# Rework of the reciprocal square root, the top-2 expert choice and the final combine-and-store stage of an AdaLN attention plus mixture-of-experts kernel

A Trainium2 kernel in raw Bass, reviewed for correctness before it was run.

## The reference

~~~python
import numpy as np
import jax
import jax.numpy as jnp
def _softmax(x, axis=-1):
    return jax.nn.softmax(x, axis=axis)
def _gelu(x):
    return jax.nn.gelu(x, approximate=True)
def _silu(x):
    return jax.nn.silu(x)
def _sigmoid(x):
    return jax.nn.sigmoid(x)
def _layernorm(x, axis=-1, eps=1e-05):
    m = jnp.mean(x, axis=axis, keepdims=True)
    v = jnp.var(x, axis=axis, keepdims=True)
    return (x - m) / jnp.sqrt(v + eps)
def _scatter_add(tgt, idx, src, axis=0):
    return tgt.at[idx].add(src)
def _segment_sum(src, seg, n):
    return jax.ops.segment_sum(src, seg, n)
kernel_name = 'mk_adaln_d1_jaxref_r8_8e65b1'
def setup_inputs(seed: int=0):
    np.random.seed(seed)
    _w = jnp.asarray
    def _L0_attn_setup():
        import jax, jax.numpy as jnp
        import numpy as np
        B, N, D, H = (4, 512, 128, 16)
        HD = D // H
        EPS_NORM = 1e-12
        EPS_LN = 1e-05
        def _silu(x):
            return x * jax.nn.sigmoid(x)
        def _simple_gla(q, k, v, f):
            qT = jnp.moveaxis(q, 1, 0)
            kT = jnp.moveaxis(k, 1, 0)
            vT = jnp.moveaxis(v, 1, 0)
            fT = jnp.moveaxis(f, 1, 0)
            def step(S, inp):
                qt, kt, vt, ft = inp
                S = jnp.exp(ft)[..., None, None] * S + kt[..., :, None] * vt[..., None, :]
                o = jnp.einsum('bhk,bhkv->bhv', qt, S)
                return (S, o)
            S0 = jnp.zeros((q.shape[0], q.shape[2], q.shape[3], v.shape[3]), q.dtype)
            _, o = jax.lax.scan(step, S0, (qT, kT, vT, fT))
            return jnp.moveaxis(o, 0, 1)
        key = jax.random.key(seed)
        ks = jax.random.split(key, 9)
        s = 0.02
        return {'x': jax.random.normal(ks[0], (B, N, D), jnp.float32), 'Wq': jax.random.normal(ks[1], (D, D), jnp.float32) * s, 'Wk': jax.random.normal(ks[2], (D, D), jnp.float32) * s, 'Wv': jax.random.normal(ks[3], (D, D), jnp.float32) * s, 'Wf': jax.random.normal(ks[4], (H, D), jnp.float32) * s, 'Wg1': jax.random.normal(ks[5], (HD, D), jnp.float32) * s, 'Wg2': jax.random.normal(ks[6], (D, HD), jnp.float32) * s, 'ln_w': jnp.ones((D,), jnp.float32), 'Wo': jax.random.normal(ks[7], (D, D), jnp.float32) * s}
    _L0_attn_in = _L0_attn_setup()
    def _L0_ffn_setup():
        import jax, jax.numpy as jnp
        import numpy as np
        B, S, DIM = (2, 256, 128)
        HID = 256
        E, NSH, TOPK = (8, 2, 2)
        def _ffn(x, w1, w2, w3):
            return jax.nn.silu(x @ w1.T) * (x @ w3.T) @ w2.T
        key = jax.random.key(seed)
        ks = jax.random.split(key, 8)
        sc = 0.02
        return {'x': jax.random.normal(ks[0], (B, S, DIM), jnp.float32), 'router_w': jax.random.normal(ks[1], (E, DIM), jnp.float32) * sc, 'expert_bias': jnp.zeros((E,), jnp.float32), 'w1': jax.random.normal(ks[2], (E, HID, DIM), jnp.float32) * sc, 'w3': jax.random.normal(ks[3], (E, HID, DIM), jnp.float32) * sc, 'w2': jax.random.normal(ks[4], (E, DIM, HID), jnp.float32) * sc, 'sw1': jax.random.normal(ks[5], (NSH, HID, DIM), jnp.float32) * sc, 'sw3': jax.random.normal(ks[6], (NSH, HID, DIM), jnp.float32) * sc, 'sw2': jax.random.normal(ks[7], (NSH, DIM, HID), jnp.float32) * sc}
    _L0_ffn_in = _L0_ffn_setup()
    _L0_c = _w((lambda *s: np.random.randn(*s).astype(np.float32) * 0.05)(4, 128))
    _L0_wmod = _w((lambda *s: np.random.randn(*s).astype(np.float32) * 0.05)(128, 6 * 128) * 128 ** (-0.5))
    _d = {'L0_attn_x': _L0_attn_in['x'], 'L0_attn_Wq': _L0_attn_in['Wq'], 'L0_attn_Wk': _L0_attn_in['Wk'], 'L0_attn_Wv': _L0_attn_in['Wv'], 'L0_attn_Wf': _L0_attn_in['Wf'], 'L0_attn_Wg1': _L0_attn_in['Wg1'], 'L0_attn_Wg2': _L0_attn_in['Wg2'], 'L0_attn_ln_w': _L0_attn_in['ln_w'], 'L0_attn_Wo': _L0_attn_in['Wo'], 'L0_ffn_router_w': _L0_ffn_in['router_w'], 'L0_ffn_expert_bias': _L0_ffn_in['expert_bias'], 'L0_ffn_w1': _L0_ffn_in['w1'], 'L0_ffn_w3': _L0_ffn_in['w3'], 'L0_ffn_w2': _L0_ffn_in['w2'], 'L0_ffn_sw1': _L0_ffn_in['sw1'], 'L0_ffn_sw3': _L0_ffn_in['sw3'], 'L0_ffn_sw2': _L0_ffn_in['sw2'], 'L0_c': _L0_c, 'L0_wmod': _L0_wmod}
    _x0 = _d['L0_attn_x']
    _d['L0_attn_x'] = jax.random.normal(jax.random.fold_in(jax.random.key(seed), 1), (4, 1024, 128), dtype=_x0.dtype)
    del _x0
    return _d
def reference(L0_attn_x, L0_attn_Wq, L0_attn_Wk, L0_attn_Wv, L0_attn_Wf, L0_attn_Wg1, L0_attn_Wg2, L0_attn_ln_w, L0_attn_Wo, L0_ffn_router_w, L0_ffn_expert_bias, L0_ffn_w1, L0_ffn_w3, L0_ffn_w2, L0_ffn_sw1, L0_ffn_sw3, L0_ffn_sw2, L0_c, L0_wmod):
    def _L0_attn_ref(x, Wq, Wk, Wv, Wf, Wg1, Wg2, ln_w, Wo):
        import jax, jax.numpy as jnp
        import numpy as np
        B, N, D, H = (4, 512, 128, 16)
        HD = D // H
        EPS_NORM = 1e-12
        EPS_LN = 1e-05
        def _silu(x):
            return x * jax.nn.sigmoid(x)
        def _simple_gla(q, k, v, f):
            qT = jnp.moveaxis(q, 1, 0)
            kT = jnp.moveaxis(k, 1, 0)
            vT = jnp.moveaxis(v, 1, 0)
            fT = jnp.moveaxis(f, 1, 0)
            def step(S, inp):
                qt, kt, vt, ft = inp
                S = jnp.exp(ft)[..., None, None] * S + kt[..., :, None] * vt[..., None, :]
                o = jnp.einsum('bhk,bhkv->bhv', qt, S)
                return (S, o)
            S0 = jnp.zeros((q.shape[0], q.shape[2], q.shape[3], v.shape[3]), q.dtype)
            _, o = jax.lax.scan(step, S0, (qT, kT, vT, fT))
            return jnp.moveaxis(o, 0, 1)
        b, n, d = x.shape
        q = _silu(x @ Wq.T).reshape(b, n, H, HD)
        k = _silu(x @ Wk.T).reshape(b, n, H, HD)
        v = _silu(x @ Wv.T).reshape(b, n, H, HD)
        f = jax.nn.log_sigmoid(x @ Wf.T)
        k = k / jnp.maximum(jnp.linalg.norm(k, axis=-1, keepdims=True), EPS_NORM)
        o = _simple_gla(q, k, v, f).reshape(b, n, d)
        gate = jax.nn.sigmoid(x @ Wg1.T @ Wg2.T)
        o = o * gate
        mu = jnp.mean(o, axis=-1, keepdims=True)
        xc = o - mu
        var = jnp.mean(xc * xc, axis=-1, keepdims=True)
        o = xc / jnp.sqrt(var + EPS_LN) * ln_w
        return o @ Wo.T
    def _L0_ffn_ref(x, router_w, expert_bias, w1, w3, w2, sw1, sw3, sw2):
        import jax, jax.numpy as jnp
        import numpy as np
        B, S, DIM = (2, 256, 128)
        HID = 256
        E, NSH, TOPK = (8, 2, 2)
        def _ffn(x, w1, w2, w3):
            return jax.nn.silu(x @ w1.T) * (x @ w3.T) @ w2.T
        bs, sl, d = x.shape
        xf = x.reshape(-1, d)
        shared = jnp.zeros_like(xf)
        for i in range(sw1.shape[0]):
            shared = shared + _ffn(xf, sw1[i], sw2[i], sw3[i])
        logits = xf @ router_w.T + expert_bias
        rw, sel = jax.lax.top_k(logits, TOPK)
        rw = jax.nn.softmax(rw.astype(jnp.float32), axis=-1).astype(x.dtype)
        onehot = jax.nn.one_hot(sel, E, dtype=x.dtype)
        combine = jnp.einsum('tk,tke->te', rw, onehot)
        def body(acc, ew):
            e1, e3, e2, cw = ew
            acc = acc + cw[:, None] * _ffn(xf, e1, e2, e3)
            return (acc, None)
        out, _ = jax.lax.scan(body, jnp.zeros_like(xf), (w1, w3, w2, combine.T))
        out = out + shared
        return out.reshape(bs, sl, -1)
    x = L0_attn_x
    mod = (_silu(L0_c) @ L0_wmod).reshape(L0_c.shape[0], 6, 1, -1)
    sa, ca, ga, sb, cb, gb = (mod[:, 0], mod[:, 1], mod[:, 2], mod[:, 3], mod[:, 4], mod[:, 5])
    ga = (2 * (ga >= 0) - 1) * jnp.maximum(jnp.abs(ga), 0.25)
    gb = (2 * (gb >= 0) - 1) * jnp.maximum(jnp.abs(gb), 0.25)
    h = _layernorm(x, axis=-1) * (1 + ca) + sa
    x = x + ga * _L0_attn_ref(h, L0_attn_Wq, L0_attn_Wk, L0_attn_Wv, L0_attn_Wf, L0_attn_Wg1, L0_attn_Wg2, L0_attn_ln_w, L0_attn_Wo)
    h = _layernorm(x, axis=-1) * (1 + cb) + sb
    x = x + gb * _L0_ffn_ref(h, L0_ffn_router_w, L0_ffn_expert_bias, L0_ffn_w1, L0_ffn_w3, L0_ffn_w2, L0_ffn_sw1, L0_ffn_sw3, L0_ffn_sw2)
    return x
_drawn_inputs = setup_inputs
def setup_inputs(seed=0):
    import zlib
    import numpy as np
    out = dict(_drawn_inputs(seed))
    spreads = {'L0_attn_ln_w': (1.0, 0.6), 'L0_ffn_expert_bias': (0.0, 0.8)}
    factors = {'L0_attn_Wf': 8.0,
     'L0_attn_Wg1': 8.0,
     'L0_attn_Wg2': 8.0,
     'L0_ffn_router_w': 8.0,
     'L0_ffn_w1': 8.0,
     'L0_ffn_w3': 8.0,
     'L0_ffn_w2': 8.0,
     'L0_ffn_sw1': 8.0,
     'L0_ffn_sw3': 8.0,
     'L0_ffn_sw2': 8.0}
    for name, (base, spread) in spreads.items():
        noise = np.random.default_rng([zlib.crc32(name.encode()), seed]).standard_normal(out[name].shape)
        drawn = base * np.exp(spread * noise) if base else spread * noise
        out[name] = jnp.asarray(drawn.astype(out[name].dtype))
    for name, factor in factors.items():
        out[name] = (out[name] * factor).astype(out[name].dtype)
    return out
~~~

## The kernel before

This version passed the check below.

Parts that the change does not touch are left out, as marked.

~~~python
from contextlib import ExitStack
import concourse.bass as bass
from concourse import mybir
ALU = mybir.AluOpType
ACT = mybir.ActivationFunctionType
AX = mybir.AxisListType
F32 = mybir.dt.float32
F32R = mybir.dt.float32r
I32 = mybir.dt.int32
P = 128
TB = 512
NT = TB // P
RSQRT_SEED = 0x5F3759DF
BIG = 3.0e38
def wait(eng, sem, value):
    if isinstance(value, int) and value <= 0:
        return
    eng.wait_ge(sem, value)
class Chain:
    def __init__(self, eng, sem, before):
        self.eng, self.sem, self.before, self.n = eng, sem, before, 0
    def __call__(self, ins):
        self.n += 1
        ins.then_inc(self.sem, 1)
        self.eng.wait_ge(self.sem, self.before + self.n)
def rsqrt(dve, link, y, x, t):
    link(dve.tensor_scalar(t.bitcast(I32), x.bitcast(I32), 1, None, ALU.logical_shift_right))
    link(dve.tensor_scalar(y.bitcast(I32), t.bitcast(I32), -1, RSQRT_SEED, ALU.mult, ALU.add))
    for _ in range(3):
        link(dve.tensor_tensor(t, x, y, ALU.mult))
        link(dve.scalar_tensor_tensor(t, t, -0.5, y, ALU.mult, ALU.mult))
        link(dve.scalar_tensor_tensor(y, t, 1.5, y, ALU.add, ALU.mult))
RSQRT_STEPS = 11
U = 12
RING = 4
V = 4
AHEAD, BEHIND_T, BEHIND_D = 2, 2, 3
def build(nc, x, cmod, attw, wg12, w13T, w2T, bias, consts, ids, tiles, pads, H, out):
    B, N, D = x.shape
    HD = D // H
    NEXP = bias.shape[0]
    NFF = w13T.shape[1]
    NSH = NFF - NEXP
    HID = w13T.shape[2] // 2
    NB = B * N // TB
    BPB = N // TB
    NC = HID // P
    NF1 = NSH * NC
    NTOK = B * N
    REG = NTOK + P
    NTILE = tiles.shape[1] - NEXP
    TURNS = NTILE // U
    ROW = P + 1
    assert D == P and NC == 2 and NSH == 2 and HD == 8 and N % TB == 0
    assert NTILE % U == 0 and U % RING == 0 and NTILE >= 2 * NTOK // P + NEXP - 1 and TURNS >= 3
    h_dram = nc.dram_tensor("h_dram", [NEXP * REG + (NTILE - 2 * NTOK // P) * P, ROW], F32).ap()
    y_dram = nc.dram_tensor("y_dram", [2 * NTOK + pads.shape[0] * P, P], F32).ap()
    y_tiles = y_dram[0:2 * NTOK].rearrange("(n p) d -> p n d", p=P)
    x_tiles = x.rearrange("b (k t p) d -> (b k) p t d", t=NT, p=P)
    out_tiles = out.rearrange("b (k t p) d -> p (b k t) d", t=NT, p=P)
    with ExitStack() as ctx:
        def sb(name, shape, dt=F32):
            return ctx.enter_context(nc.sbuf_tensor(name, shape, dt))
        def sem(name):
            return ctx.enter_context(nc.semaphore(name))
        def parts(whole, *widths):
            ends = [sum(widths[:n + 1]) for n in range(len(widths))]
            return [whole[:, e - w:e] for e, w in zip(ends, widths)]
        consts_sb = sb("consts_sb", list(consts.shape))
        ident, head_ones, block_diag, center, before, ones, mean_col, rank, keep, region = \
            parts(consts_sb, P, H, P, P, P, P, 1, NEXP, NB, NEXP)
        ids_sb = sb("ids_sb", [P, 2, NB * NT], I32)
        tiles_sb = sb("tiles_sb", [1, NTILE + NEXP])
# ... lines 74 to 76 left out
        cmod_sb = sb("cmod_sb", [P, B + 6 * P])
        c_sb, wmod_sb = parts(cmod_sb, B, 6 * P)
        sc = sb("sc", [P, B])
        sc_wide = sb("sc_wide", [P, B, P])
# ... lines 81 to 90 left out
        attw_sb = sb("attw_sb", [P, 4 * P + H + 1 + NEXP])
        wqkv_sb, wf_sb, wo_sb, lnw_sb, rw_sb = parts(attw_sb, 3 * P, H, P, 1, NEXP)
        wg_sb = sb("wg_sb", [HD, 2 * P])
        wg1_sb, wg2_sb = parts(wg_sb, P, P)
        wo_ln = sb("wo_ln", [P, P])
        wo_blk = sb("wo_blk", [P, NB, P])
        w13_hi = sb("w13_hi", [P, NFF, NC * 2 * P], F32R)
        w13_lo = sb("w13_lo", [P, NFF, NC * 2 * P], F32R)
        w2_sb = sb("w2_sb", [P, NFF, NC, P])
        bias_sb = sb("bias_sb", [P, NEXP])
        xall = sb("xall", [P, NB * NT, P])
        bn = sb("bn", [P, NB * NT, 6])
        mv = sb("mv", [P, NB * NT, 2])
# ... lines 104 to 118 left out
        ksq = sb("ksq", [P, TB])
        sq = sb("sq", [P, NT * H + NT])
        rsq = sb("rsq", [P, NT * H + NT])
        rtmp = sb("rtmp", [P, NT * H + NT])
        n2, ovar = parts(sq, NT * H, NT)
        rn, orstd = parts(rsq, NT * H, NT)
        rn_wide = sb("rn_wide", [P, NT, H, HD])
        khat = sb("khat", [P, TB])
        upd = sb("upd", [P, 3, TB])
        S = sb("S", [P, HD, TB])
        S0 = sb("S0", [P, HD])
        qS = sb("qS", [P, 2, TB])
        og = sb("og", [P, TB])
        oc = sb("oc", [P, TB])
        oc_sq = sb("oc_sq", [P, TB])
        carrier = sb("carrier", [P, 4])
        bn2 = sb("bn2", [P, NT, 6])
        mv2 = sb("mv2", [P, NT, 2])
        var2 = sb("var2", [P, NT])
        rstd2 = sb("rstd2", [P, NT])
        nmr2 = sb("nmr2", [P, NT])
        tmp2 = sb("tmp2", [P, NT])
        xn2 = sb("xn2", [P, NT, P])
        h2 = sb("h2", [P, 2, NT, ROW])
        h2T_hi = sb("h2T_hi", [P, TB], F32R)
        h2T_lo = sb("h2T_lo", [P, TB], F32R)
        lg = sb("lg", [P, NT, NEXP])
        eq = sb("eq", [P, NT, NEXP])
        hot = sb("hot", [P, 2, NT, NEXP])
        both = sb("both", [P, NT, NEXP])
        earlier = sb("earlier", [P, NEXP])
        now = sb("now", [P, NEXP])
        lg2 = sb("lg2", [P, NT, NEXP])
        m1 = sb("m1", [P, NT])
        m2 = sb("m2", [P, NT])
        r1 = sb("r1", [P, NT])
        r2 = sb("r2", [P, NT])
        dif = sb("dif", [P, NT])
        wt = sb("wt", [P, 2, NB * NT])
        tanh_d = sb("tanh_d", [P, NT])
        place = sb("place", [P, NT, NEXP])
        chosen = sb("chosen", [P, 2, NT, NEXP])
        target = sb("target", [P, 2, NT])
        target_i = sb("target_i", [P, 2, NT], I32)
        work = sb("work", [P, NFF * TB])
        w13 = work[:, :].rearrange("p (e n) -> p e n", n=TB)
        G, silu, shared, h2T = parts(work, NF1 * TB, NC * TB, TB, TB)
        G = G.rearrange("p (c n) -> p c n", n=TB)
        silu = silu.rearrange("p (c n) -> p c n", n=TB)
        shared = shared.rearrange("p (t n) -> p t n", n=P)
        gain_a, gain_b1, gsign, gabs = (a[:, :].rearrange("p (b n) -> p b n", n=P) for a in
                                       (og, oc, oc_sq, xn2[:, :, :].rearrange("p t n -> p (t n)")))
        counts = sb("counts", [1, NEXP])
        ntiles_i = sb("ntiles_i", [1, NEXP], I32)
        ntiles = sb("ntiles", [1, NEXP])
        last = sb("last", [1, NEXP])
        jump = sb("jump", [1, NEXP])
        pad_row = sb("pad_row", [1, NEXP], I32)
        past, skip = (a[0:1, :, :].rearrange("p a n -> p (a n)")[:, 0:NTILE * NEXP].rearrange("p (j e) -> p j e", e=NEXP)
                      for a in (upd, qS))
        tile_sum = sb("tile_sum", [1, 2, NTILE])
        tile_row = sb("tile_row", [1, NTILE], I32)
        tile_expert = sb("tile_expert", [1, NTILE + BEHIND_D], I32)
        rows, y_sb, t_silu = (a.rearrange("p (u n) -> p u n", n=n) for a, n in zip(
            parts(S[:, :, :].rearrange("p v n -> p (v n)"), U * ROW, U * P, 2 * HID), (ROW, P, HID)))
        t_G = upd[:, 0:2, :].rearrange("p a (r n) -> p (a r) n", n=HID)
        t_GT = qS[:, :, :].rearrange("p a (r n) -> p (a r) n", n=HID)
        t_hi, t_lo = (a[:, :].rearrange("p (r n) -> p r n", n=P) for a in (vT_hi, vT_lo))
        y_in = S[:, :, :].rearrange("p (k u) n -> p u k n", u=V)
        total = work[:, 0:V * TB].rearrange("p (u n) -> p u n", n=TB)
        ff = [ctx.enter_context(nc.psum_tensor(f"ff{n}", [P, TB], F32)) for n in range(4)]
        ybank = ctx.enter_context(nc.psum_tensor("ybank", [P, TB], F32))
        at = [ctx.enter_context(nc.psum_tensor(f"at{n}", [P, TB], F32)) for n in range(2)]
        obank = ctx.enter_context(nc.psum_tensor("obank", [P, TB], F32))
        ld = {n: sem("ld_" + n) for n in ("consts", "mod", "attw", "x0", "xrest", "w13", "w2", "table")}
        s_set = sem("s_set")
        s_sc = sem("s_sc")
        s_scw = sem("s_scw")
        s_mod = sem("s_mod")
        s_rows = sem("s_rows")
        s_gain_b = sem("s_gain_b")
        s_watt = sem("s_watt")
        s_watt_hi = sem("s_watt_hi")
        s_watt_lo = sem("s_watt_lo")
        s_gains = sem("s_gains")
# ... lines 204 to 252 left out
        s_rt = sem("s_rt")
        s_dif = sem("s_dif")
        s_tanh = sem("s_tanh")
        s_wt = sem("s_wt")
# ... lines 257 to 279 left out
        s_tf1 = sem("s_tf1")
        s_tsilu = sem("s_tsilu")
        s_tG = sem("s_tG")
        s_tGt = sem("s_tGt")
        s_tGT = sem("s_tGT")
        s_tf2 = sem("s_tf2")
        s_ty = sem("s_ty")
        s_tcar = sem("s_tcar")
        s_yin = [sem(f"s_yin{u}") for u in range(V)]
        s_part = sem("s_part")
        s_sum = sem("s_sum")
        s_fin = sem("s_fin")
        s_out3 = sem("s_out3")
        s_store = [sem(f"s_store{u}") for u in range(V)]
        TGT_STEPS = 6
        RT_STEPS = 12
        block = ctx.enter_context(nc.Block())
        def blocks(eng, body):
            body(0, False, True, True)
            body(1, True, True, True)
            with eng.Fori(2, NB - 1) as i:
                body(i, True, True, True)
            body(NB - 1, True, True, False)
            body(NB, True, False, False)
        ORDER = (1, 3, 2, 4, 0)
        def bank_of(b, n):
            if isinstance(b, int) and b == 0:
                return at[(n + 1) % 2]
            return ff[(0, 2, 0, 3, 2)[n]]
        def norm_bank(b):
            return ff[0] if isinstance(b, int) and b == 0 else ff[1]
        def turns(eng, body):
            body(0, True, False)
            with eng.Fori(1, TURNS - 1) as q:
                body(q, False, False)
            body(TURNS - 1, False, True)
        def step(f, q, u, off, first, last):
            turn, slot = divmod(u + off, U)
            if not (first and turn < 0) and not (last and turn > 0):
                f(q + turn if turn else q, slot)
        def groups(eng, body):
            body(0)
            with eng.Fori(1, NB // V) as m:
                body(m)
        @block.sync
        def _(sp):
            sp.dma_start(cmod_sb[:, :], cmod).then_inc(ld["mod"], 16)
            sp.dma_start(xall[:, 0:NT, :], x_tiles[0]).then_inc(ld["x0"], 16)
            sp.dma_start(attw_sb[:, :], attw).then_inc(ld["attw"], 16)
            sp.dma_start(wg_sb[:, :], wg12).then_inc(ld["attw"], 16)
            sp.dma_start(consts_sb[:, :], consts).then_inc(ld["consts"], 16)
            sp.dma_start(bias_sb[:, :], bias.partition_broadcast(P)).then_inc(ld["attw"], 16)
            for b in range(1, NB):
                sp.dma_start(xall[:, b * NT:(b + 1) * NT, :], x_tiles[b]).then_inc(ld["xrest"], 16)
            sp.dma_start(ids_sb[:, :, :], ids).then_inc(ld["table"], 16)
            sp.dma_start(tiles_sb[:, :], tiles).then_inc(ld["table"], 16)
            sp.dma_start(w13, w13T).then_inc(ld["w13"], 16)
            sp.dma_start(w2_sb[:, :, :, :], w2T).then_inc(ld["w2"], 16)
            sp.dma_start(h_dram[NEXP * REG:, :].rearrange("(n p) w -> n p w", p=P),
                         pads[NEXP:, :, :]).then_inc(s_pad, 16)
            sp.wait_ge(s_prow, 1)
            for e in range(NEXP):
                r = sp.value_load(pad_row[0:1, e:e + 1], min_val=e * REG, max_val=e * REG + NTOK)
                sp.dma_start(h_dram[bass.ds(r, P), :], pads[e, :, :]).then_inc(s_pad, 16)
            sp.wait_ge(s_table, 1)
            sp.wait_ge(s_pad, 16 * (NEXP + 1))
            sp.wait_ge(s_scatter, 16 * 2 * NT * NB)
            def body(q, first, last):
                for u in range(U):
                    r = sp.value_load(tile_row[0:1, bass.ds(q * U + u, 1)], min_val=0, max_val=h_dram.shape[0] - P)
                    wait(sp, s_yrow[u], 16 * q)
                    sp.dma_start(rows[:, u, :], h_dram[bass.ds(r, P), :]).then_inc(s_trow[u], 16)
            turns(sp, body)
            for u in range(U):
                sp.wait_ge(s_yrow[u], 16 * TURNS)
            def body(m):
                for u in range(V):
                    wait(sp, s_sum, V * m + u + 1 - V)
                    for k in range(2):
                        sp.dma_start(y_in[:, u, k, :].rearrange("p (t n) -> p t n", n=P),
                                     y_tiles[:, bass.ds(k * NB * NT + (V * m + u) * NT, NT), :]).then_inc(s_yin[u], 16)
            groups(sp, body)
        LD = {"consts": 16, "mod": 16, "attw": 3 * 16, "x0": 16, "xrest": (NB - 1) * 16, "w13": 16, "w2": 16, "table": 32}
        @block.tensor
        def _(pe):
            def split3(dst, w_hi, w_lo, h_hi, h_lo):
                pe.matmul(dst, w_hi, h_hi, start=True, stop=False)
                pe.matmul(dst, w_hi, h_lo, start=False, stop=False)
                return pe.matmul(dst, w_lo, h_hi, start=False, stop=True)
            pe.wait_ge(ld["mod"], LD["mod"])
            pe.wait_ge(ld["attw"], LD["attw"])
            pe.wait_ge(s_scw, 1)
            for n, j in enumerate((0, 1, 3, 4)):
                pe.matmul(ff[0][:, n * B:(n + 1) * B], wmod_sb[:, j * P:(j + 1) * P], sc[:, :], start=True, stop=True)
            pe.matmul(ff[3][:, 0:P], wg1_sb[:, :], wg2_sb[:, :], start=True, stop=True).then_inc(s_mod, 1)
            def by_row(bank, j):
                for b in range(B):
# ... lines 377 to 381 left out
            def transpose_x1(b):
                wait(pe, s_xn1, b + 1)
                bank = at[0] if isinstance(b, int) and b == 0 else obank
                if isinstance(b, int) and b == 1:
                    pe.wait_ge(s_row2, 1)
                elif isinstance(b, int) and b == 0:
                    pass
                else:
# ... lines 390 to 397 left out
            def project(b, n, f=None):
                if n == 0:
                    wait(pe, s_hT_hi, b + 1)
                    wait(pe, s_hT_lo, b + 1)
                    if isinstance(b, int) and b == 1:
                        pe.wait_ge(s_norm, 1)
                    if f is not None:
# ... lines 405 to 653 left out
        def _(act):
# ... lines 655 to 663 left out
            def modulate_1(b):
# ... lines 665 to 667 left out
                act.activation(hT[:, :], bank[:, :], ACT.Identity, bias=shift1[:, bass.ds(b, 1)],
                               scale=scale1[:, bass.ds(b, 1)]).then_inc(s_hT, 1)
                wait(act, s_hT, b + 1)
                wait(act, s_proj, 5 * b)
# ... lines 672 to 677 left out
            modulate_1(0)
            def activate(b, n, dst, func, scale=1.0):
                wait(act, s_proj, 5 * b + n + 1)
                act.activation(dst[:, :], bank_of(b, n)[:, :], func, scale=scale).then_inc(s_act, 1)
            def take_k(b):
                wait(act, s_khat, b)
# ... lines 684 to 711 left out
            def body(i, ffn, attn, pre):
# ... lines 713 to 739 left out
                if ffn:
# ... lines 741 to 743 left out
                    silu_chunk(0, 1)
                    wait(act, s_dif, f + 1)
                    wait(act, s_wt, f)
                    act.activation(tanh_d[:, :], dif[:, :], ACT.Tanh, scale=0.5).then_inc(s_tanh, 1)
                    silu_chunk(1, 0)
                    silu_chunk(1, 1)
# ... lines 750 to 759 left out
                if attn:
                    wait(act, s_st2, i + 1)
                    wait(act, s_mod2, 2 * i)
                    for t in range(NT):
                        ins = act.activation(xn2[:, t, :],
                                             xall[:, :, :].rearrange("p n d -> p (n d)")[:, bass.ds((i * NT + t) * P, P)],
                                             ACT.Identity, bias=nmr2[:, t:t + 1], scale=rstd2[:, t:t + 1])
                    ins.then_inc(s_xn2, 1)
# ... lines 768 to 785 left out
                wait(act, s_tf2, j + 1)
                wait(act, s_yrow[u], 16 * q)
                act.activation(y_sb[:, u, :], (ybank, obank)[u % 2][:, 0:P], ACT.Copy).then_inc(s_ty, 1)
            def body(q, start, end):
                for u in range(U):
                    silu_rows(q, u)
                    step(hi, q, u, AHEAD, start, end)
                    step(take_y, q, u, -BEHIND_D, start, end)
                if end:
                    for n in range(BEHIND_D):
                        take_y(q, U - BEHIND_D + n)
            for u in range(AHEAD):
                hi(0, u)
            turns(act, body)
            def body(m):
                def part(u):
                    wait(act, s_yin[u], 32 * m + 32)
                    wait(act, s_store[u], 16 * m)
                    for t in range(NT):
                        ins = act.activation(total[:, u, t * P:(t + 1) * P], y_in[:, u, 0, t * P:(t + 1) * P], ACT.Copy,
                                             scale=wt[:, 0, bass.ds((V * m + u) * NT + t, 1)])
                    ins.then_inc(s_part, 1)
                def store(u):
                    wait(act, s_out3, V * m + u + 1)
                    act.dma_start(out_tiles[:, bass.ds((V * m + u) * NT, NT), :],
                                  total[:, u, :].rearrange("p (t n) -> p t n", n=P)).then_inc(s_store[u], 16)
                for u in range(V + 2):
                    if u < V:
                        part(u)
                    if u >= 2:
                        store(u - 2)
            groups(act, body)
            for u in range(V):
                act.wait_ge(s_store[u], 16 * (NB // V))
        @block.gpsimd
        def _(pool):
            def split_h(b):
                wait(pool, s_hT_hi, b + 1)
                wait(pool, s_proj, 5 * b)
                pool.tensor_tensor(hT_lo[:, :], hT[:, :], hT_hi[:, :].bitcast(F32), ALU.subtract).then_inc(s_hT_lo, 1)
            def split_v(b):
                wait(pool, s_vb, HD * b)
                wait(pool, s_v_hi, b + 1)
                pool.tensor_tensor(vT_lo[:, :], vT[:, :], vT_hi[:, :].bitcast(F32), ALU.subtract).then_inc(s_v_lo, 1)
            def add_shared(f):
                g = gain_b[:, :, :].rearrange("p b n -> p (b n)")[:, bass.ds(f * P, P)].unsqueeze(1) \
                    .broadcast_to([P, NT, P])
                if isinstance(f, int) and f == 0:
                    pool.wait_ge(s_gain_b, 1)
                wait(pool, s_shared, f + 1)
                pool.tensor_tensor(shared[:, :, :], shared[:, :, :], g, ALU.mult).then_inc(s_shg, 1)
                wait(pool, s_shg, f + 1)
                x_f = xall[:, bass.ds(f * NT, NT), :]
                pool.tensor_tensor(x_f, x_f, shared[:, :, :], ALU.add).then_inc(s_xsh, 1)
            split_h(0)
            split_v(0)
            def body(i, ffn, attn, pre):
# ... lines 843 to 847 left out
                for v in range(HD - 1):
                    if attn:
                        query(v)
                    if v == 1 and ffn:
                        wait(pool, s_f1, NF1 * f)
                        wait(pool, s_h2_hi, f + 1)
                        pool.tensor_tensor(h2T_lo[:, :], h2T[:, :], h2T_hi[:, :].bitcast(F32), ALU.subtract) \
                            .then_inc(s_h2_lo, 1)
                    if v == 3 and pre:
                        split_h(i + 1)
                if isinstance(i, int) and i == 0:
                    for e in range(NFF // 2):
                        pool.wait_ge(s_w13_hi, e + 1)
                        pool.tensor_tensor(w13_lo[:, e, :], w13[:, e, :], w13_hi[:, e, :].bitcast(F32), ALU.subtract) \
                            .then_inc(s_w13_lo, 1)
                if ffn:
# ... lines 864 to 868 left out
                    wait(pool, s_ids, f + 1)
                    pool.tensor_tensor(carrier[:, 2:3], keep[:, 0:1], keep[:, 0:1], ALU.mult).then_inc(s_car, 1)
                    for k in range(2):
                        for t in range(NT):
# ... lines 873 to 877 left out
                if attn:
# ... lines 879 to 887 left out
                    wait(pool, s_mod2, 2 * i + 1)
                    pool.tensor_tensor(h2[:, 0, :, 0:P], h2[:, 0, :, 0:P], row(shift2_row), ALU.add).then_inc(s_mod2, 1)
            blocks(pool, body)
            add_shared(NB - 1)
            def body(q, start, end):
                for u in range(U):
# ... lines 894 to 896 left out
                    wait(pool, s_trow[u], 16 * q + 16)
                    pool.tensor_tensor(carrier[:, 3:4], keep[:, 0:1], keep[:, 0:1], ALU.mult).then_inc(s_tcar, 1)
                    pool.indirect_dma_start(
                        out=y_dram[:, :], out_offset=bass.IndirectOffsetOnAxis(ap=rows[:, u, P:P + 1].bitcast(I32), axis=0),
                        in_=y_sb[:, u, :], in_offset=None).then_inc(s_yrow[u], 16)
            turns(pool, body)
            def body(m):
                for u in range(V):
                    wait(pool, s_sum, V * m + u + 1)
                    g = gain_b[:, :, :].rearrange("p b n -> p (b n)")[:, bass.ds((V * m + u) * P, P)].unsqueeze(1) \
                        .broadcast_to([P, NT, P])
                    tot = total[:, u, :].rearrange("p (t n) -> p t n", n=P)
                    pool.tensor_tensor(tot, tot, g, ALU.mult).then_inc(s_fin, 1)
            groups(pool, body)
        @block.vector
        def _(dve):
# ... lines 913 to 925 left out
            dve.wait_ge(s_sc, 1)
            dve.tensor_copy(sc_wide[:, :, :], sc[:, :].unsqueeze(2).broadcast_to([P, B, P])).then_inc(s_scw, 1)
            dve.wait_ge(ld["x0"], LD["x0"])
            raw_statistics(0, NT)
# ... lines 930 to 968 left out
            def table_of_tiles():
                link = Chain(dve, s_tab, 0)
                dve.wait_ge(s_total, 1)
                link(dve.tensor_copy(counts[:, :], at[0][0:1, 0:NEXP]))
                link(dve.tensor_tensor(pad_row[:, :], counts[:, :], region[0:1, :], ALU.add))
                dve.nop().then_inc(s_prow, 1)
                link(dve.tensor_scalar(ntiles_i[:, :], counts[:, :], float(P - 1), None, ALU.add))
                link(dve.tensor_scalar(ntiles_i[:, :], ntiles_i[:, :], P.bit_length() - 1, None, ALU.logical_shift_right))
                link(dve.tensor_copy(ntiles[:, :], ntiles_i[:, :]))
                link(dve.tensor_tensor_scan(last[:, :], one_row, ntiles[:, :], 0.0, ALU.mult, ALU.add))
                link(dve.tensor_scalar(jump[:, :], ntiles[:, :], float(-P), float(REG), ALU.mult, ALU.add))
                table = [1, NTILE, NEXP]
                link(dve.tensor_tensor(past[:, :, :], tile_no.unsqueeze(2).broadcast_to(table),
                                       last[:, :].unsqueeze(1).broadcast_to(table), ALU.is_ge))
                link(dve.tensor_tensor(skip[:, :, :], past[:, :, :], jump[:, :].unsqueeze(1).broadcast_to(table), ALU.mult))
                link(dve.tensor_reduce(tile_sum[:, 0, :], past[:, :, :], AX.X, ALU.add))
                link(dve.tensor_reduce(tile_sum[:, 1, :], skip[:, :, :], AX.X, ALU.add))
                link(dve.tensor_scalar(tile_expert[:, BEHIND_D:], tile_sum[:, 0, :], float(NEXP - 1), None, ALU.min))
                link(dve.scalar_tensor_tensor(tile_row[:, :], tile_no, float(P), tile_sum[:, 1, :], ALU.mult, ALU.add))
                dve.nop().then_inc(s_table, 1)
            def take_norms(b):
                wait(dve, s_n2, b + 1)
                return dve.tensor_scalar(n2, norm_bank(b)[:, 0:NT * H], 1e-24, None, ALU.max)
            def widen_norms(b):
                wait(dve, s_rnT, b)
                dve.tensor_copy(rn_wide[:, :, :, :], rn.rearrange("p (t h) -> p t h", h=H).unsqueeze(3)
                                .broadcast_to([P, NT, H, HD])).then_inc(s_rnw, 1)
            norm_link = Chain(dve, s_norm, 0)
            norm_link(take_norms(0))
            rsqrt(dve, norm_link, rn, n2, rtmp[:, 0:NT * H])
            widen_norms(0)
            def body(i, ffn, attn, pre):
                f = i - 1
                def product(e, c):
                    n = NC * e + c
                    wait(dve, s_f2, f)
                    wait(dve, s_silu, NF1 * f + n + 1)
                    dve.tensor_tensor(G[:, n, :], ff[2 * c + 1][:, :], silu[:, c, :], ALU.mult).then_inc(s_G, 1)
                wide = [P, NT, NEXP]
                def choose():
                    link = Chain(dve, s_rt, RT_STEPS * f)
                    wait(dve, s_logit, f + 1)
                    wait(dve, s_tgt, TGT_STEPS * f)
                    link(dve.tensor_tensor(lg[:, :, :], ybank[:, 0:NT * NEXP].rearrange("p (t e) -> p t e", e=NEXP),
                                           bias_sb[:, :].unsqueeze(1).broadcast_to(wide), ALU.add))
                    rk = rank[:, :].unsqueeze(1).broadcast_to(wide)
                    def largest(l, m, r, k):
                        link(dve.tensor_reduce(m[:, :], l[:, :, :], AX.X, ALU.max))
                        link(dve.tensor_tensor(eq[:, :, :], l[:, :, :], m[:, :].unsqueeze(2).broadcast_to(wide), ALU.is_equal))
                        link(dve.tensor_tensor(eq[:, :, :], eq[:, :, :], rk, ALU.mult))
                        link(dve.tensor_reduce(r[:, :], eq[:, :, :], AX.X, ALU.max))
                        link(dve.tensor_tensor(hot[:, k, :, :], eq[:, :, :], r[:, :].unsqueeze(2).broadcast_to(wide),
                                               ALU.is_equal))
                    largest(lg, m1, r1, 0)
                    link(dve.scalar_tensor_tensor(lg2[:, :, :], hot[:, 0, :, :], -BIG, lg[:, :, :], ALU.mult, ALU.add))
                    largest(lg2, m2, r2, 1)
                    assert link.n == RT_STEPS
                    wait(dve, s_tanh, f)
                    dve.tensor_tensor(dif[:, :], m1[:, :], m2[:, :], ALU.subtract).then_inc(s_dif, 1)
                def count():
                    wait(dve, s_pos, f)
                    wait(dve, s_rt, RT_STEPS * (f + 1))
                    dve.tensor_tensor(both[:, :, :], hot[:, 0, :, :], hot[:, 1, :, :], ALU.add).then_inc(s_both, 1)
                def weigh():
                    wait(dve, s_tanh, f + 1)
                    for k, sign in enumerate((0.5, -0.5)):
                        ins = dve.tensor_scalar(wt[:, k, bass.ds(f * NT, NT)], tanh_d[:, :], sign, 0.5, ALU.mult, ALU.add)
                    ins.then_inc(s_wt, 1)
                def targets():
                    link = Chain(dve, s_tgt, TGT_STEPS * f)
                    wait(dve, s_pos, f + 1)
                    link(dve.tensor_tensor(place[:, :, :], ybank[:, TB // 2:TB // 2 + NT * NEXP]
                                           .rearrange("p (t e) -> p t e", e=NEXP),
                                           region[:, :].unsqueeze(1).broadcast_to(wide), ALU.add))
                    link(dve.tensor_tensor(chosen[:, :, :, :], hot[:, :, :, :],
                                           place[:, :, :].unsqueeze(1).broadcast_to([P, 2, NT, NEXP]), ALU.mult))
                    link(dve.tensor_reduce(target[:, :, :], chosen[:, :, :, :], AX.X, ALU.add))
                    wait(dve, s_scatter, 16 * 2 * NT * f)
                    link(dve.tensor_copy(target_i[:, :, :], target[:, :, :]))
                    link(dve.tensor_reduce(now[:, :], both[:, :, :].rearrange("p t e -> p e t"), AX.X, ALU.add))
                    link(dve.tensor_tensor(earlier[:, :], earlier[:, :], now[:, :], ALU.add))
                    assert link.n == TGT_STEPS
                    dve.nop().then_inc(s_target, 1)
                    own = ids_sb[:, :, bass.ds(f * NT, NT)]
                    dve.tensor_tensor(h2[:, :, :, P].bitcast(I32), own, own, ALU.max).then_inc(s_ids, 1)
                def start_state():
                    wait(dve, s_qS, (HD - 1) * i)
                    wait(dve, s_scan, HD * i)
                    dve.tensor_scalar(S0[:, :], S[:, :, TB - 1], keep[:, bass.ds(i, 1)], None, ALU.mult).then_inc(s_S0, 1)
                def normalise_k():
                    wait(dve, s_rnT, i + 1)
# ... lines 1060 to 1083 left out
                def residual():
                    link = Chain(dve, s_ln, RSQRT_STEPS * i)
                    wait(dve, s_var, i + 1)
                    if pre:
                        take_norms(i + 1)
                    dve.tensor_scalar(ovar, at[0][:, 0:NT], 1e-5, None, ALU.add).then_inc(s_varc, 1)
                    dve.wait_ge(s_varc, i + 1)
                    rsqrt(dve, link, rsq[:, :], sq[:, :], rtmp[:, :])
# ... lines 1092 to 1178 left out
            def lo(q, u):
                j = q * U + u
                wait(dve, s_thi, j + 1)
                wait(dve, s_tf1, j - RING + 1)
                dve.tensor_tensor(t_lo[:, u % RING, :], at[u % 2][:, 0:P], t_hi[:, u % RING, :].bitcast(F32), ALU.subtract) \
                    .then_inc(s_tlo, 1)
            def gated(q, u):
# ... lines 1186 to 1201 left out
                    for n in range(BEHIND_T):
                        take_GT(q, U - BEHIND_T + n)
            for u in range(AHEAD):
                lo(0, u)
            turns(dve, body)
            def body(m):
                def add_second(u):
                    wait(dve, s_part, V * m + u + 1)
                    for t in range(NT):
                        c = slice(t * P, (t + 1) * P)
                        ins = dve.scalar_tensor_tensor(total[:, u, c], y_in[:, u, 1, c], wt[:, 1, bass.ds((V * m + u) * NT + t, 1)],
                                                       total[:, u, c], ALU.mult, ALU.add)
                    ins.then_inc(s_sum, 1)
                def add_x(u):
                    wait(dve, s_fin, V * m + u + 1)
                    tot = total[:, u, :].rearrange("p (t n) -> p t n", n=P)
                    dve.tensor_tensor(tot, tot, xall[:, bass.ds((V * m + u) * NT, NT), :], ALU.add).then_inc(s_out3, 1)
                for u in range(V + 1):
                    if u < V:
                        add_second(u)
                    if u >= 1:
                        add_x(u - 1)
            groups(dve, body)
def gather_src(block_diag, ident, v, H, HD):
    return block_diag[:, :].rearrange("p (h k) -> p h k", k=HD)[:, :, v]
def constants(H, HD, NEXP, NB, BPB):
    import numpy as np
    p = np.arange(P)
    parts = [
        np.eye(P),
        p[:, None] // HD == np.arange(H)[None, :],
        p[:, None] // HD == p[None, :] // HD,
# ... lines 1234 to 1236 left out
        np.full((P, 1), 1.0 / P),
        np.broadcast_to(NEXP - np.arange(NEXP), (P, NEXP)),
        np.broadcast_to(np.arange(NB) % BPB != 0, (P, NB)),
        np.broadcast_to(np.arange(NEXP) * (NB * TB + P), (P, NEXP)),
    ]
    return np.concatenate([np.asarray(a, np.float32) for a in parts], axis=1)
def tables(NTOK, NEXP):
    import numpy as np
    tile = np.arange(NTOK // P)
    ids = np.arange(P)[:, None, None] + tile[None, None, :] * P + np.array([0, NTOK])[None, :, None]
# ... lines 1247 to 1252 left out
def kernel(L0_attn_x, L0_attn_Wq, L0_attn_Wk, L0_attn_Wv, L0_attn_Wf, L0_attn_Wg1, L0_attn_Wg2, L0_attn_ln_w,
           L0_attn_Wo, L0_ffn_router_w, L0_ffn_expert_bias, L0_ffn_w1, L0_ffn_w3, L0_ffn_w2, L0_ffn_sw1, L0_ffn_sw3,
           L0_ffn_sw2, L0_c, L0_wmod):
    import numpy as np
    import concourse.bacc as bacc
    from concourse.bass_utils import run_bass_kernel_spmd
    x = np.asarray(L0_attn_x)
    B, N, D = x.shape
    H = L0_attn_Wf.shape[0]
    NEXP, HID = L0_ffn_w1.shape[:2]
    NC = HID // P
# ... lines 1264 to 1266 left out
    NFF = w1.shape[0]
# ... lines 1268 to 1285 left out
    for name, a in arrays.items():
        a = np.ascontiguousarray(a)
        in_map[f"in_{name}"] = a
        args.append(nc.dram_tensor(f"in_{name}", a.shape, mybir.dt.from_np(a.dtype), kind="ExternalInput").ap())
    args.append(H)
    args.append(nc.dram_tensor("out_0", x.shape, mybir.dt.from_np(x.dtype), kind="ExternalOutput").ap())
# ... lines 1292 to 1295 left out
~~~

## The change

The change shortens dependent Vector-engine chains and takes the output DMAs off the Activation queue. The reciprocal square root does one Newton step and one third-order step instead of three Newton steps. The router takes both largest logits from one `dve.max` per token tile and builds both one-hot masks from them, with ties going to the lowest expert index. The last stage writes its sum to a separate buffer `res`, which the sync engine stores while the next group's loads and partial sums are already running.

~~~diff
--- before.py
+++ after.py
@@ -10,9 +10,8 @@
 P = 128
 TB = 512
 NT = TB // P
 RSQRT_SEED = 0x5F3759DF
-BIG = 3.0e38
 def wait(eng, sem, value):
     if isinstance(value, int) and value <= 0:
         return
     eng.wait_ge(sem, value)
@@ -25,13 +24,17 @@
         self.eng.wait_ge(self.sem, self.before + self.n)
 def rsqrt(dve, link, y, x, t):
     link(dve.tensor_scalar(t.bitcast(I32), x.bitcast(I32), 1, None, ALU.logical_shift_right))
     link(dve.tensor_scalar(y.bitcast(I32), t.bitcast(I32), -1, RSQRT_SEED, ALU.mult, ALU.add))
-    for _ in range(3):
-        link(dve.tensor_tensor(t, x, y, ALU.mult))
-        link(dve.scalar_tensor_tensor(t, t, -0.5, y, ALU.mult, ALU.mult))
-        link(dve.scalar_tensor_tensor(y, t, 1.5, y, ALU.add, ALU.mult))
-RSQRT_STEPS = 11
+    link(dve.tensor_tensor(t, x, y, ALU.mult))
+    link(dve.scalar_tensor_tensor(t, t, -0.5, y, ALU.mult, ALU.mult))
+    link(dve.scalar_tensor_tensor(y, t, 1.5, y, ALU.add, ALU.mult))
+    root = 0.375 ** 0.5
+    link(dve.scalar_tensor_tensor(t, x, root, y, ALU.mult, ALU.mult))
+    link(dve.tensor_tensor(t, t, y, ALU.mult))
+    link(dve.scalar_tensor_tensor(t, t, -1.25 / root, t, ALU.add, ALU.mult))
+    link(dve.scalar_tensor_tensor(y, t, 1.875, y, ALU.add, ALU.mult))
+RSQRT_STEPS = 9
 U = 12
 RING = 4
 V = 4
 AHEAD, BEHIND_T, BEHIND_D = 2, 2, 3
@@ -50,9 +53,9 @@
     REG = NTOK + P
     NTILE = tiles.shape[1] - NEXP
     TURNS = NTILE // U
     ROW = P + 1
-    assert D == P and NC == 2 and NSH == 2 and HD == 8 and N % TB == 0
+    assert D == P and NC == 2 and NEXP == 8 and NSH == 2 and HD == 8 and N % TB == 0
     assert NTILE % U == 0 and U % RING == 0 and NTILE >= 2 * NTOK // P + NEXP - 1 and TURNS >= 3
     h_dram = nc.dram_tensor("h_dram", [NEXP * REG + (NTILE - 2 * NTOK // P) * P, ROW], F32).ap()
     y_dram = nc.dram_tensor("y_dram", [2 * NTOK + pads.shape[0] * P, P], F32).ap()
     y_tiles = y_dram[0:2 * NTOK].rearrange("(n p) d -> p n d", p=P)
@@ -130,9 +133,9 @@
         qS = sb("qS", [P, 2, TB])
         og = sb("og", [P, TB])
         oc = sb("oc", [P, TB])
         oc_sq = sb("oc_sq", [P, TB])
-        carrier = sb("carrier", [P, 4])
+        carrier = sb("carrier", [P, 5])
         bn2 = sb("bn2", [P, NT, 6])
         mv2 = sb("mv2", [P, NT, 2])
         var2 = sb("var2", [P, NT])
         rstd2 = sb("rstd2", [P, NT])
@@ -142,18 +145,15 @@
         h2 = sb("h2", [P, 2, NT, ROW])
         h2T_hi = sb("h2T_hi", [P, TB], F32R)
         h2T_lo = sb("h2T_lo", [P, TB], F32R)
         lg = sb("lg", [P, NT, NEXP])
-        eq = sb("eq", [P, NT, NEXP])
+        eq = sb("eq", [P, 2, NT, NEXP])
         hot = sb("hot", [P, 2, NT, NEXP])
         both = sb("both", [P, NT, NEXP])
         earlier = sb("earlier", [P, NEXP])
         now = sb("now", [P, NEXP])
-        lg2 = sb("lg2", [P, NT, NEXP])
-        m1 = sb("m1", [P, NT])
-        m2 = sb("m2", [P, NT])
-        r1 = sb("r1", [P, NT])
-        r2 = sb("r2", [P, NT])
+        top = sb("top", [P, NT, 8])
+        r = sb("r", [P, 2, NT])
         dif = sb("dif", [P, NT])
         wt = sb("wt", [P, 2, NB * NT])
         tanh_d = sb("tanh_d", [P, NT])
         place = sb("place", [P, NT, NEXP])
@@ -184,9 +184,9 @@
         t_G = upd[:, 0:2, :].rearrange("p a (r n) -> p (a r) n", n=HID)
         t_GT = qS[:, :, :].rearrange("p a (r n) -> p (a r) n", n=HID)
         t_hi, t_lo = (a[:, :].rearrange("p (r n) -> p r n", n=P) for a in (vT_hi, vT_lo))
         y_in = S[:, :, :].rearrange("p (k u) n -> p u k n", u=V)
-        total = work[:, 0:V * TB].rearrange("p (u n) -> p u n", n=TB)
+        total, res = (a.rearrange("p (u n) -> p u n", n=TB) for a in parts(work, V * TB, V * TB))
         ff = [ctx.enter_context(nc.psum_tensor(f"ff{n}", [P, TB], F32)) for n in range(4)]
         ybank = ctx.enter_context(nc.psum_tensor("ybank", [P, TB], F32))
         at = [ctx.enter_context(nc.psum_tensor(f"at{n}", [P, TB], F32)) for n in range(2)]
         obank = ctx.enter_context(nc.psum_tensor("obank", [P, TB], F32))
@@ -291,9 +291,9 @@
         s_fin = sem("s_fin")
         s_out3 = sem("s_out3")
         s_store = [sem(f"s_store{u}") for u in range(V)]
         TGT_STEPS = 6
-        RT_STEPS = 12
+        RT_STEPS = 9
         block = ctx.enter_context(nc.Block())
         def blocks(eng, body):
             body(0, False, True, True)
             body(1, True, True, True)
@@ -351,15 +351,27 @@
                     sp.dma_start(rows[:, u, :], h_dram[bass.ds(r, P), :]).then_inc(s_trow[u], 16)
             turns(sp, body)
             for u in range(U):
                 sp.wait_ge(s_yrow[u], 16 * TURNS)
-            def body(m):
+            def load(m, u):
+                wait(sp, s_sum, V * m + u + 1 - V)
+                for k in range(2):
+                    sp.dma_start(y_in[:, u, k, :].rearrange("p (t n) -> p t n", n=P),
+                                 y_tiles[:, bass.ds(k * NB * NT + (V * m + u) * NT, NT), :]).then_inc(s_yin[u], 16)
+            def store(m, u):
+                wait(sp, s_out3, V * m + u + 1)
+                sp.dma_start(out_tiles[:, bass.ds((V * m + u) * NT, NT), :],
+                             res[:, u, :].rearrange("p (t n) -> p t n", n=P)).then_inc(s_store[u], 16)
+            for u in range(V):
+                load(0, u)
+            with sp.Fori(1, NB // V) as m:
                 for u in range(V):
-                    wait(sp, s_sum, V * m + u + 1 - V)
-                    for k in range(2):
-                        sp.dma_start(y_in[:, u, k, :].rearrange("p (t n) -> p t n", n=P),
-                                     y_tiles[:, bass.ds(k * NB * NT + (V * m + u) * NT, NT), :]).then_inc(s_yin[u], 16)
-            groups(sp, body)
+                    load(m, u)
+                    store(m - 1, u)
+            for u in range(V):
+                store(NB // V - 1, u)
+            for u in range(V):
+                sp.wait_ge(s_store[u], 16 * (NB // V))
         LD = {"consts": 16, "mod": 16, "attw": 3 * 16, "x0": 16, "xrest": (NB - 1) * 16, "w13": 16, "w2": 16, "table": 32}
         @block.tensor
         def _(pe):
             def split3(dst, w_hi, w_lo, h_hi, h_lo):
@@ -797,27 +809,16 @@
             for u in range(AHEAD):
                 hi(0, u)
             turns(act, body)
             def body(m):
-                def part(u):
+                for u in range(V):
                     wait(act, s_yin[u], 32 * m + 32)
-                    wait(act, s_store[u], 16 * m)
+                    wait(act, s_out3, V * m + u + 1 - V)
                     for t in range(NT):
                         ins = act.activation(total[:, u, t * P:(t + 1) * P], y_in[:, u, 0, t * P:(t + 1) * P], ACT.Copy,
                                              scale=wt[:, 0, bass.ds((V * m + u) * NT + t, 1)])
                     ins.then_inc(s_part, 1)
-                def store(u):
-                    wait(act, s_out3, V * m + u + 1)
-                    act.dma_start(out_tiles[:, bass.ds((V * m + u) * NT, NT), :],
-                                  total[:, u, :].rearrange("p (t n) -> p t n", n=P)).then_inc(s_store[u], 16)
-                for u in range(V + 2):
-                    if u < V:
-                        part(u)
-                    if u >= 2:
-                        store(u - 2)
             groups(act, body)
-            for u in range(V):
-                act.wait_ge(s_store[u], 16 * (NB // V))
         @block.gpsimd
         def _(pool):
             def split_h(b):
                 wait(pool, s_hT_hi, b + 1)
@@ -1010,22 +1011,27 @@
                     wait(dve, s_logit, f + 1)
                     wait(dve, s_tgt, TGT_STEPS * f)
                     link(dve.tensor_tensor(lg[:, :, :], ybank[:, 0:NT * NEXP].rearrange("p (t e) -> p t e", e=NEXP),
                                            bias_sb[:, :].unsqueeze(1).broadcast_to(wide), ALU.add))
-                    rk = rank[:, :].unsqueeze(1).broadcast_to(wide)
-                    def largest(l, m, r, k):
-                        link(dve.tensor_reduce(m[:, :], l[:, :, :], AX.X, ALU.max))
-                        link(dve.tensor_tensor(eq[:, :, :], l[:, :, :], m[:, :].unsqueeze(2).broadcast_to(wide), ALU.is_equal))
-                        link(dve.tensor_tensor(eq[:, :, :], eq[:, :, :], rk, ALU.mult))
-                        link(dve.tensor_reduce(r[:, :], eq[:, :, :], AX.X, ALU.max))
-                        link(dve.tensor_tensor(hot[:, k, :, :], eq[:, :, :], r[:, :].unsqueeze(2).broadcast_to(wide),
+                    dve.memset(carrier[:, 4:5], 0.0)
+                    for t in range(NT):
+                        ins = dve.max(top[:, t, :], lg[:, t, :])
+                    link(ins)
+                    pair = [P, 2, NT, NEXP]
+                    link(dve.tensor_tensor(eq[:, :, :, :], lg[:, :, :].unsqueeze(1).broadcast_to(pair),
+                                           top[:, :, 0:2].rearrange("p t k -> p k t").unsqueeze(3).broadcast_to(pair), ALU.is_equal))
+                    link(dve.tensor_tensor(eq[:, :, :, :], eq[:, :, :, :],
+                                           rank[:, :].unsqueeze(1).unsqueeze(1).broadcast_to(pair), ALU.mult))
+                    def highest(k):
+                        link(dve.tensor_reduce(r[:, k, :], eq[:, k, :, :], AX.X, ALU.max))
+                        link(dve.tensor_tensor(hot[:, k, :, :], eq[:, k, :, :], r[:, k, :].unsqueeze(2).broadcast_to(wide),
                                                ALU.is_equal))
-                    largest(lg, m1, r1, 0)
-                    link(dve.scalar_tensor_tensor(lg2[:, :, :], hot[:, 0, :, :], -BIG, lg[:, :, :], ALU.mult, ALU.add))
-                    largest(lg2, m2, r2, 1)
+                    highest(0)
+                    link(dve.scalar_tensor_tensor(eq[:, 1, :, :], hot[:, 0, :, :], -2.0 * NEXP, eq[:, 1, :, :], ALU.mult, ALU.add))
+                    highest(1)
                     assert link.n == RT_STEPS
                     wait(dve, s_tanh, f)
-                    dve.tensor_tensor(dif[:, :], m1[:, :], m2[:, :], ALU.subtract).then_inc(s_dif, 1)
+                    dve.tensor_tensor(dif[:, :], top[:, :, 0], top[:, :, 1], ALU.subtract).then_inc(s_dif, 1)
                 def count():
                     wait(dve, s_pos, f)
                     wait(dve, s_rt, RT_STEPS * (f + 1))
                     dve.tensor_tensor(both[:, :, :], hot[:, 0, :, :], hot[:, 1, :, :], ALU.add).then_inc(s_both, 1)
@@ -1213,10 +1219,11 @@
                                                        total[:, u, c], ALU.mult, ALU.add)
                     ins.then_inc(s_sum, 1)
                 def add_x(u):
                     wait(dve, s_fin, V * m + u + 1)
-                    tot = total[:, u, :].rearrange("p (t n) -> p t n", n=P)
-                    dve.tensor_tensor(tot, tot, xall[:, bass.ds((V * m + u) * NT, NT), :], ALU.add).then_inc(s_out3, 1)
+                    wait(dve, s_store[u], 16 * m)
+                    tot, dst = (a[:, u, :].rearrange("p (t n) -> p t n", n=P) for a in (total, res))
+                    dve.tensor_tensor(dst, tot, xall[:, bass.ds((V * m + u) * NT, NT), :], ALU.add).then_inc(s_out3, 1)
                 for u in range(V + 1):
                     if u < V:
                         add_second(u)
                     if u >= 1:
~~~

## The check

The check is the build for the chip, then a run in the instruction-level simulator with its race detector on. The run must end, and the outputs must be finite and agree with the reference within bounds. The ways it can end:

A. it passes
B. a data race: two accesses to the same memory (SBUF, PSUM or DRAM) that nothing orders, a PSUM bank conflict among them
C. a semaphore race: a wait that different increments can meet, or an increment or clear that is not ordered with a wait and can change what the wait sees
D. deadlock or hang: instructions wait on each other for ever, whether the build finds the cycle, the simulator stops, or the run times out
E. NaN or inf turns up in an output or on the way
F. wrong values: finite, but they differ from the reference by more than the check allows
G. a read of memory that was never written or still holds another tile's data, or an access out of bounds
H. the build refuses the kernel: no space, an operand or instruction that the hardware rules do not allow, or a check of the builder such as low-precision accumulation
I. the chip stops the program with an error

## The review, before the run

**Store stage, semaphores.** NB = 4·1024/512 = 8 and V = 4, so there are two groups.
- SP issues `load(0,u)` with no effective wait, since u+1−4 ≤ 0. It then runs one `Fori` trip, m = 1. `load(1,u)` waits s_sum ≥ u+1 and `store(0,u)` waits s_out3 ≥ u+1. Finally `store(1,u)` waits s_out3 ≥ 5+u.
- DVE `add_x(1,u)` waits `s_store[u]` ≥ 16, which `store(0,u)` supplies. That store needs only group-0 work, so no cycle closes.
- ACT's second group waits s_yin[u] ≥ 64 and s_out3 ≥ u+1. Both come from group-0 progress and `load(1,u)`.
- The closing wait `16 * (NB // V)` is 32, which is two stores per slot.
- `store(1,u)` cannot be in flight with `store(0,u)`, because `add_x(1,u)` lies between them. No wait on `s_store[u]` can therefore be met by a mix of DMAs.

**Buffers in the store stage.**
- `total[u]`: ACT rewrites it after `wait(act, s_out3, V * m + u + 1 - V)`, when `add_x` of the previous group has read it. The chain s_part → s_sum → s_fin → s_out3 covers every access between.
- `res[u]`: the store reads it after s_out3, and DVE rewrites it after `s_store[u]`.
- `y_in[u]`: it is reloaded after s_sum, which implies that ACT's read (s_part) is done.

**Aliasing of `res`.** This place needs the most care. `work` has 10·TB columns. `res` takes 4·TB to 8·TB, the bytes of `silu`, `shared` and `h2T`; the old code reused only `G`.
- `silu` is last read by DVE itself, after s_silu.
- `shared` is last read by the Pool instruction that also writes `xall`. `add_x` already depended on that `xall` write.
- `h2T` is read by Pool for `h2T_lo`, and by the router path that ends in s_logit, which DVE awaits.
- The visible tile-phase scratch lies in S, upd, qS and vT, not in `work`.

All of these precede s_fin of the first group.

**Expert choice.**
- Links: lg 1, max 1, compare 1, rank 1, `highest(0)` 2, exclusion 1, `highest(1)` 2. The sum is 9, equal to `RT_STEPS`.
- `dve.max` gets 8 inputs and writes 8 outputs, and the new assert fixes NEXP == 8. Only the last of four carries the increment; in-order completion is already relied on in `weigh` and `add_second`.
- With a tie at the top, `top[...,1]` equals `top[...,0]` and `eq[1]` holds both ranks. Adding −16 at the first choice leaves the next index as the maximum. Without a tie, the first choice becomes −16 and the real second has rank ≥ 1. Both masks are one-hot.
- `top` is read by `dif`. The next `max` follows `weigh`, which waits s_tanh and so follows s_dif.
- The `top` operand of the compare has three free dimensions that do not merge. The Trainium skill's page "DVE: scalar operands, raw-bit mode, write accounting and state across instructions" gives tensor_tensor three 3-D patterns, and partitions are counted separately, so it fits.
- `carrier[:, 4:5]` is a fresh column that no visible code reads. Successive memsets are separated by s_rt waits.

**Reciprocal square root.**
- Steps: 2 + 3 + 4 = 9, equal to `RSQRT_STEPS`.
- With a = x·y², the polynomial is 0.375a² − 1.25a + 1.875, the correct third-order form.
- The seed error of about 3.4% becomes about 1.8e-3 after Newton, then about 2.5·e³ ≈ 1.3e-8, below fp32 rounding.
- The floor of 1e-24 gives y ≈ 1e12. The products x·root·y, then ·y, stay in range.

**Space and names.** SBUF grows by about 100 bytes per partition. The new `r` is shadowed only inside SP's own functions in the shown code. Omitted lines could hold a literal step count or a use of `BIG` or `m1`, but the shown counts are symbolic.

The least trusted places are the wider reuse of `work` by `res` and the new `dve.max` section. Neither shows a fault.

Chances: A 0.88, B 0.04, C 0.01, D 0.01, E 0.01, F 0.02, G 0.01, H 0.02, I 0.00.

Forecast: A

## The result

The version passed the check.

## Which parts matter

Each of these was run through the same check:

- the change without its part at lines 14 to 33 (from `BIG = 3.0e38`) of the kernel before: passed the check
- the change without its part at lines 355 to 803 (from `def body(m):`) of the kernel before: deadlocked ("DeadlockException: Deadlock detected! / simulate(): machine quiescent with 21 timeline(s) still parked — deadlock: /   core 0 I-4786: parked on SemWait { wait: SyncWait { sync_type: semaphore, id: 229, ant_name: Some("s_sum"), wait_mode: sem_ge_imm, wait_value: Some(1), wait_reg: None }, receive_overhead_ns: 35 }")

## Why

The version passed the build and the simulator run with the race detector on. The places below carry the risk.

**Stores moved to the sync engine.** NB is 8 and V is 4, so there are two groups of four slots.
- SP first issues all four `load(0, u)`. Its one loop trip then issues `load(m, u)` and `store(m - 1, u)` for each slot.
- The lead matters because DVE runs `add_second(1)` before `add_x(0)`. `store(0, 0)` needs s_out3 at 1, so it also needs the loads of slots 0 and 1, and both are already issued.
- A single loop of `load(m, u)` then `store(m, u)` would hang (not run). `store(0, 0)` would stand before `load(0, 1)` on SP and wait for `add_x(0)`. That waits behind `add_second(1)`, which needs the load.
- Each `s_store[u]` receives 16 from each of two stores, which matches the closing `16 * (NB // V)`.

**Run without lines 355 to 803.** It deadlocked, and the line numbers show why.
- The part restores the old SP body, `def part(u):` and its `wait(act, s_store[u], 16 * m)`; the s_yin wait is the same in both versions. The removal of the old ACT store and calling loop, from line 808, stays applied.
- ACT's group body then defines `part` and never calls it, so nothing increments s_part.
- In code order, Pool's final `wait(pool, s_sum, V * m + u + 1)` stands before DVE's `wait(dve, s_part, V * m + u + 1)` in `add_second`. DVE is stuck at its first such wait and never increments s_sum. Pool's first wait, for 1, therefore never ends.
- This fits the printed parked wait on s_sum with value 1. SP's first wait in the second group of the restored loop also asks for s_sum at 1, so the message does not name the engine. It is a missing producer, not a cycle. It shows that these edits must move together; it does not test each wait alone.

**Reuse of `total` and `res`.**
- ACT rewrites `total[u]` after `wait(act, s_out3, V * m + u + 1 - V)`, when `add_x` has read it.
- DVE rewrites `res[u]` after `wait(dve, s_store[u], 16 * m)`. Without that line, `add_x` of group 1 could overwrite bytes that the group-0 store still reads (not run).
- `res` covers columns 2048 to 4095 of `work`. `silu`, `shared` and `h2T` end exactly there.
- Pool's last use of `shared`, in `add_shared(NB - 1)`, stands before its final multiply in the Pool program. `add_x` waits for that multiply through s_fin.

**Expert choice.**
- The links are 1 + 1 + 1 + 1 + 2 + 1 + 2 = 9, which is `RT_STEPS`. An old value of 12 would fail `assert link.n == RT_STEPS`.
- With a tie for first, `eq[:, 1]` holds the ranks of all tied experts. Adding `-2.0 * NEXP` at the first choice leaves the next index as the maximum. Without that step, both masks would name the same expert on a tie (not run).
- Without any tie, the second expert's rank is at least 1 and every other entry is at most 0.

**Reciprocal square root.** With a = x·y², the last four steps give y·(0.375a² − 1.25a + 1.875). A seed error near 3.4% falls to about 1.8e-3, then to about 1.4e-8. The old and new forms both passed: the run without lines 14 to 33 kept three Newton steps and 11 links.

The evidence does not settle whether any drawn input has tied logits, what the `carrier[:, 4:5]` memset is for, or how much time the change saves. No run isolates the router change or the DVE half of the store stage.

## On a chip

The simulator pass leaves open whether `dve.max` on a chip returns values bit-equal to its inputs, which the `ALU.is_equal` compare relies on; nothing shown settles this. The store waits themselves count full multiples of 16, which the Trainium skill's page "DMA: Bandwidth & Descriptors" gives as the only sign that all data of a DMA has landed. No chip timing is shown.

## The review in hindsight

The forecast of A was right. The deciding step was to count the store stage over both groups: two stores per slot against a closing wait of 32, and `add_x(1,u)` waiting for no store of its own group. Mapping `res` onto the exact columns of `silu`, `shared` and `h2T`, and naming their last readers, covered one of the two places it trusted least. The count of nine links and the tie case covered the router's step count and its masks.

Two steps were thinner than the rest. "That store needs only group-0 work, so no cycle closes" is true, but it does not say that SP must issue the group-0 loads of slots 0 and 1 before its first store, or why. The reason is that DVE puts `add_second(1)` ahead of `add_x(0)`. The review also accepted the compare's three unmergeable free dimensions from a page that mentions three 3-D patterns only in passing; the passing build confirmed it.

## What to carry to other kernels

When a DMA moves to another engine's queue, trace that queue together with the loads already on it. A store placed before a load can close a cycle if the consumer needs the next slot's load before it finishes the current slot.
Move the producer's calls, the waits and the closing waits together: the run that kept half of such a move stopped because a helper that increments a semaphore was defined and never called.
When a new buffer aliases a shared scratch area, compute its column range, find the last read and the last write of every view it covers, and name the wait that orders the new writes after them.
